# A change to a kernel

A Trainium2 kernel in raw Bass. Each change is traced through the code before it is run; then its result is given, and at the end why.

## The inputs

From the reference program:

~~~python
kernel_name = 'mk_seq_postln_d2_jaxref_r8_0b02cb'
~~~

The reference program's inputs, by name, type and shape:

~~~text
L0_attn_x: float32 [32, 256, 128]
L0_attn_W_in: float32 [256, 128]
L0_attn_conv_w: float32 [128, 4]
L0_attn_conv_b: float32 [128]
L0_attn_W_dt: float32 [128, 128]
L0_attn_b_dt: float32 [128]
L0_attn_A_log: float32 [128, 16]
L0_attn_Bp: float32 [128, 16]
L0_attn_Cp: float32 [128, 16]
L0_attn_Dp: float32 [128]
L0_attn_W_out: float32 [128, 128]
L0_ffn_w1_w: float32 [512, 128]
L0_ffn_w1_s: float32 [512]
L0_ffn_w2_w: float32 [512, 128]
L0_ffn_w2_s: float32 [512]
L0_ffn_h1_w: float32 [512, 512]
L0_ffn_h1_s: float32 [512]
L0_ffn_h2_w: float32 [512, 512]
L0_ffn_h2_s: float32 [512]
L0_ffn_w3_w: float32 [128, 512]
L0_ffn_w3_s: float32 [128]
L1_attn_Wq: float32 [128, 1024]
L1_attn_Wk: float32 [128, 1024]
L1_attn_Wv: float32 [128, 1024]
L1_attn_W_pre_th: float32 [16, 16]
L1_attn_W_post_th: float32 [16, 16]
L1_attn_mem_k: float32 [16, 4, 64]
L1_attn_mem_v: float32 [16, 4, 64]
L1_attn_head_scale_params: float32 [1, 16, 1, 1]
L1_attn_Wg: float32 [128, 1024]
L1_attn_bg: float32 [1024]
L1_attn_Wo: float32 [1024, 128]
L1_ffn_w1_w: float32 [512, 128]
L1_ffn_w1_s: float32 [512]
L1_ffn_w2_w: float32 [512, 128]
L1_ffn_w2_s: float32 [512]
L1_ffn_h1_w: float32 [512, 512]
L1_ffn_h1_s: float32 [512]
L1_ffn_h2_w: float32 [512, 512]
L1_ffn_h2_s: float32 [512]
L1_ffn_w3_w: float32 [128, 512]
L1_ffn_w3_s: float32 [128]
~~~

## The kernel

This version passes the check below. Parts that the changes do not touch are left out, as marked.

~~~python
from contextlib import ExitStack
import numpy as np
import concourse.bass as bass
from concourse import mybir
F32 = mybir.dt.float32
ALU = mybir.AluOpType
ACT = mybir.ActivationFunctionType
AXIS = mybir.AxisListType
P = 128
SEQS, SEQ = 32, 256
STATES, TAPS = 16, 4
HID = 512
HC = HID // P
HEADS, DH, MEM, TOPK = 16, 64, 4, 64
INNER = HEADS * DH
IC = INNER // P
KEYS = MEM + SEQ
# ... lines 18 to 21 left out
LN_EPS = 1e-5
# ... lines 23 to 26 left out
EXP_LN, SILU, GELU = "natural_log_exp_and_others", "silu_and_others", "gelu_and_others"
def seen_by(group):
    return MEM + QG * (group + 1)
class Room:
    def __init__(self, nc, ctx):
        self.nc, self.ctx = nc, ctx
    def sem(self, name):
        return self.ctx.enter_context(self.nc.semaphore(name))
    def sems(self, name, n):
        return [self.sem(f"{name}{i}") for i in range(n)]
    def sb(self, name, shape):
        return self.ctx.enter_context(self.nc.sbuf_tensor(name, shape, F32))
    def sbs(self, name, shape, n):
        return [self.sb(f"{name}{i}", shape) for i in range(n)]
class Root:
    STEPS = 4
    def __init__(self, sems, name):
        self.logged = sems.sem(name + "_logged")
        self.guessed = sems.sem(name + "_guessed")
        self.stepped = sems.sem(name + "_stepped")
    def act_guess(self, act, k, v, y, t):
        act.activation(t, v, ACT.Ln).then_inc(self.logged, 1)
        act.wait_ge(self.logged, k + 1)
        act.activation(y, t, ACT.Exp, scale=-0.5).then_inc(self.guessed, 1)
    def pool_step(self, pool, k, v, y, t):
        pool.wait_ge(self.guessed, k + 1)
        pool.tensor_tensor(t, y, y, ALU.mult).then_inc(self.stepped, 1)
        pool.wait_ge(self.stepped, 4 * k + 1)
        pool.tensor_tensor(t, t, v, ALU.mult).then_inc(self.stepped, 1)
        pool.wait_ge(self.stepped, 4 * k + 2)
        pool.tensor_scalar(t, t, -0.5, 1.5, ALU.mult, ALU.add).then_inc(self.stepped, 1)
# ... lines 58 to 85 stand in the diff
        k += self.base
        act.wait_ge(self.centred, k + 1)
        act.activation(self.sq[:], self.cen[:], ACT.Square).then_inc(self.squared, 1)
    def pe_var(self, pe, k, bank):
        k += self.base
        pe.wait_ge(self.squared, k + 1)
        pe.matmul(bank[:, 0:1], self.sq[:, 0:P], self.meanmat[:, 0:1], start=True, stop=True)
        pe.matmul(bank[:, 1:2], self.sq[:, P:2 * P], self.meanmat[:, 0:1], start=True, stop=True).then_inc(self.varied, 1)
    def dve_lift(self, dve, k, bank):
        k += self.base
        dve.wait_ge(self.varied, k + 1)
        dve.tensor_scalar(self.var[:], bank[:, 0:2], LN_EPS, None, ALU.add).then_inc(self.lifted, 1)
    def act_root(self, act, k):
        k += self.base
        act.wait_ge(self.lifted, k + 1)
        self.root.act_guess(act, k, self.var[:], self.rs[:], self.t[:])
    def pool_root(self, pool, k):
        k += self.base
        self.root.pool_step(pool, k, self.var[:], self.rs[:], self.t[:])
    def pe_spread(self, pe, k, bank):
        k += self.base
        pe.wait_ge(self.root.stepped, Root.STEPS * (k + 1))
        for t in range(2):
            last = pe.matmul(bank[:, t * P:(t + 1) * P], self.rs[:, t:t + 1].to_broadcast([P, P]), self.ident[:],
# ... lines 110 to 139 stand in the diff
        self.w = {k: room.sb(f"w_{self.name}{k}", shape) for k, shape in shapes.items()}
    def hidden(self, room):
        self.a, self.b = room.sb(f"{self.name}_a", [P, HC, SEQ]), room.sb(f"{self.name}_b", [P, HC, SEQ])
    def load(self, queue, d, sem):
        for k, t in self.w.items():
            queue.dma_start(t[:], d[self.name + k]).then_inc(sem, 16)
    def scale(self, k, m):
        return self.w["s"][:, k * HC + m:k * HC + m + 1]
    def pe_in(self, pe, layer, half, x, made):
        o = self.banks[layer][half]
        for m in range(2):
            c = (2 * half + m) * P
            last = pe.matmul(o[:, m * SEQ:(m + 1) * SEQ], self.w[layer][:, c:c + P], x, start=True, stop=True)
        last.then_inc(made, 1)
    def pe_w1(self, pe, half, x):
        self.pe_in(pe, "w1", half, x, self.w1_made)
    def act_silu(self, act, k, half):
# ... lines 157 to 163 left out
    def pe_w2(self, pe, half, x):
        self.pe_in(pe, "w2", half, x, self.w2_made)
    def dve_gate(self, dve, k, half):
# ... lines 167 to 175 left out
    def pe_hidden(self, pe, layer, m, src, made, ready=None):
# ... lines 177 to 184 left out
    def pe_h1(self, pe, k, m):
        k += self.base
        self.pe_hidden(pe, "h1", m, self.a, self.h1_made, (self.gated, 2 * k) if m == 0 else None)
    def act_h1(self, act, k, half):
# ... lines 189 to 195 left out
    def pe_h2(self, pe, k, m):
        k += self.base
        self.pe_hidden(pe, "h2", m, self.b, self.h2_made, (self.h1_kept, 2 * k) if m == 0 else None)
    def act_h2(self, act, k, half):
# ... lines 200 to 205 left out
        last.then_inc(self.h2_kept, 1)
    def pe_w3(self, pe, k):
        k += self.base
        o = self.banks["w3"][0]
        for c in range(HC):
            if c % 2 == 0:
                pe.wait_ge(self.h2_kept, 2 * k + c // 2 + 1)
# ... lines 213 to 222 stand in the diff
        self.d = d
        self.bank = [ctx.enter_context(nc.psum_tensor(f"bank{i}", [P, 512], F32)) for i in range(8)]
        self.x_mid = nc.dram_tensor("x_mid", [P, SEQS * SEQ], F32).ap()
        self.weights0_in, self.weights1_in = room.sem("weights0_in"), room.sem("weights1_in")
        self.ident, self.meanmat = room.sb("w_ident", [P, P]), room.sb("w_meanmat", [P, P])
        self.wq, self.wk, self.wv, self.wg = (room.sb(n, [P, INNER]) for n in ("w_wq", "w_wk", "w_wv", "w_wg"))
        self.wo = room.sb("w_wo", [P, IC, P])
        self.esel = room.sb("w_esel", [P, IC, HEADS])
        self.mask = room.sb("w_mask", [P, QG])
# ... lines 232 to 240 stand in the diff
    def load_block1(self, queue):
        parts = {"wq": self.wq, "wk": self.wk, "wv": self.wv, "wg": self.wg, "wo": self.wo, "esel": self.esel,
                 "mask": self.mask, "hv": self.hv, "mk": self.mk}
        for name, t in parts.items():
            queue.dma_start(t[:], self.d[name]).then_inc(self.weights1_in, 16)
        self.f1.load(queue, self.d, self.weights1_in)
    WEIGHTS1 = 16 * (9 + 6)
# ... lines 248 to 306 stand in the diff
        pe.wait_ge(tapped, TAPS)
# ... lines 308 to 384 stand in the diff
                act.wait_ge(delta_made, b + 1)
            if j >= ND:
# ... lines 387 to 545 stand in the diff
    scalar(nc.scalar)
    vector(nc.vector)
    gpsimd(nc.gpsimd)
    sync(nc.sync)
def attention_phase(nc, sh, ctx, out):
    d, bank, ident = sh.d, sh.bank, sh.ident
# ... lines 552 to 557 stand in the diff
    def width(g):
        return seen_by(g | 1)
    ROW = [sum(width(k) for k in range(g)) for g in range(GROUPS + 1)]
# ... lines 561 to 571 left out
    sq = room.sbs("sq", [P, 512], 2)
# ... lines 573 to 580 left out
    NXB = 3
    xb = room.sbs("xb", [P, MEM + SEQ], NXB)
    E = room.sbs("E", [P, KEYS], 4)
    W = room.sbs("W", [P, KEYS], 2)
# ... lines 585 to 594 left out
    x_loaded, y_out = sems.sems("xb_loaded", NXB), sems.sems("y_out", 2)
# ... lines 596 to 623 left out
    def seq(b):
        return 0 <= b < SEQS
# ... lines 626 to 661 left out
    def tensor(pe):
# ... lines 663 to 791 left out
        for p in range(PERIODS):
            f, r, a = p, p - 1, p - 2
            for t in range(BEATS):
# ... lines 795 to 833 left out
                if t == 25 and seq(a):
                    for half in range(2):
                        pe.wait_ge(f1.silu_made, 2 * (f1.base + a) + half + 1)
# ... lines 837 to 841 left out
                if 35 <= t < 39 and seq(a):
                    f1.pe_h2(pe, a, t - 35)
                if t == 41 and seq(a):
                    f1.pe_w3(pe, a)
# ... lines 846 to 852 stand in the diff
                if t == 48 and seq(a):
                    nd.pe_spread(pe, a, BACK[1])
                if t in (50, 51, 53, 54, 56, 57) and seq(r):
                    n = (50, 51, 53, 54, 56, 57).index(t)
                    if n == 0 and seq(a):
                        pe.wait_ge(nd.normed, nd.base + a + 1)
# ... lines 859 to 863 left out
    def scalar(act):
# ... lines 865 to 944 left out
        def g_keep(b, c2):
            act.wait_ge(g_made, IC // 2 * b + c2 + 1)
            for c in range(2):
                cc = 2 * c2 + c
                last = act.activation(gate[:, cc, :], FRONT[c2 % 2][:, c * SEQ:(c + 1) * SEQ], ACT.Tanh,
                                      bias=hh[:, IC + cc:IC + cc + 1], scale=0.5)
# ... lines 951 to 1040 left out
        for half in range(2):
# ... lines 1042 to 1261 left out
        sh = Shared(nc, ctx, d)
# ... lines 1263 to 1266 left out
def lay_out(i):
    a = {}
    as_is = lambda x: np.ascontiguousarray(np.asarray(x))
# ... lines 1270 to 1276 stand in the diff
    by_chunk = lambda x: np.asarray(x).reshape(-1, P).T
    for b in (0, 1):
        f = lambda n: np.asarray(i[f"L{b}_ffn_{n}"])
# ... lines 1280 to 1287 stand in the diff
    a["wo"] = as_is(g("Wo").reshape(IC, P, P).transpose(1, 0, 2))
    a["preT"], a["postT"] = as_is(g("W_pre_th").T), as_is(g("W_post_th").T)
    mk = g("mem_k").reshape(HEADS * MEM, DH)
    a["mk"] = np.concatenate([mk, mk], 1)
    a["mem_v"] = as_is(g("mem_v").transpose(1, 0, 2).reshape(MEM, INNER))
    scale = np.broadcast_to(g("head_scale_params").reshape(HEADS, 1), (HEADS, DH))
# ... lines 1294 to 1299 stand in the diff
        esel[DH:, c, 2 * c + 1] = 1.0
    a["esel"] = esel
    query = np.arange(P)[:, None] // HEADS
# ... lines 1303 to 1316 left out
~~~

## The check

Each version is built for the chip and then run in the instruction-level simulator with its race detector on. The run must end, and the outputs must be finite and agree with the reference within bounds. A version can fail by a data race, a semaphore race, a deadlock, NaN or inf, wrong values, a read of memory that it has not written, or a refusal by the build. The simulator fills memory that was never written with NaN and refuses most reads of bytes that still belong to an earlier tile.

## Change 1, to the kernel above

~~~diff
--- before.py
+++ after.py
@@ -58,28 +58,17 @@
         pool.wait_ge(self.stepped, 4 * k + 3)
         pool.tensor_tensor(y, y, t, ALU.mult).then_inc(self.stepped, 1)
 class Norm:
-    def __init__(self, room, sems, name, meanmat, ident, after=None):
+    def __init__(self, room, sems, name, meanmat, ident, after):
         self.cen, self.sq = room.sb(name + "_cen", [P, SEQ]), room.sb(name + "_sq", [P, SEQ])
         self.var, self.rs, self.t = (room.sb(f"{name}_{n}", [P, 2]) for n in ("var", "rs", "t"))
         self.meanmat, self.ident = meanmat, ident
-        self.base = 0
-        if after:
-            self.base = SEQS
-            self.averaged, self.centred, self.squared, self.varied = after.averaged, after.centred, after.squared, after.varied
-            self.lifted, self.spread, self.normed, self.root = after.lifted, after.spread, after.normed, after.root
-            return
-        self.averaged = sems.sem(name + "_averaged")
-        self.centred = sems.sem(name + "_centred")
-        self.squared = sems.sem(name + "_squared")
-        self.varied = sems.sem(name + "_varied")
-        self.lifted = sems.sem(name + "_lifted")
-        self.spread = sems.sem(name + "_spread")
-        self.normed = sems.sem(name + "_normed")
-        self.root = Root(sems, name)
+        self.base = SEQS
+        self.averaged, self.spread = sems.sem(name + "_averaged"), sems.sem(name + "_spread")
+        self.centred, self.squared, self.varied = after.centred, after.squared, after.varied
+        self.lifted, self.normed, self.root = after.lifted, after.normed, after.root
     def pe_mean(self, pe, bank, r):
         pe.matmul(bank[:, 0:SEQ], self.meanmat[:], r, start=True, stop=True).then_inc(self.averaged, 1)
     def dve_centre(self, dve, k, bank, r):
-        k += self.base
         dve.wait_ge(self.averaged, k + 1)
         dve.tensor_tensor(self.cen[:], r, bank[:, 0:SEQ], ALU.subtract).then_inc(self.centred, 1)
     def act_square(self, act, k):
@@ -110,30 +99,17 @@
                              start=True, stop=True)
         last.then_inc(self.spread, 1)
     def dve_finish(self, dve, k, bank, result):
-        k += self.base
         dve.wait_ge(self.spread, k + 1)
         dve.tensor_tensor(result, self.cen[:], bank[:, 0:SEQ], ALU.mult).then_inc(self.normed, 1)
 class Ffn:
-    def __init__(self, room, sems, name, banks, after=None):
+    def __init__(self, room, sems, name, banks):
         self.name = name
         self.banks = banks
-        self.base = 0
-        if after:
-            self.base = SEQS
-            self.w1_made, self.silu_made, self.w2_made, self.gated = after.w1_made, after.silu_made, after.w2_made, after.gated
-            self.h1_made, self.h1_kept, self.h2_made, self.h2_kept = after.h1_made, after.h1_kept, after.h2_made, after.h2_kept
-            self.w3_made, self.added = after.w3_made, after.added
-            return
-        self.w1_made = sems.sem(name + "_w1_made")
-        self.silu_made = sems.sem(name + "_silu_made")
-        self.w2_made = sems.sem(name + "_w2_made")
-        self.gated = sems.sem(name + "_gated")
-        self.h1_made = sems.sem(name + "_h1_made")
-        self.h1_kept = sems.sem(name + "_h1_kept")
-        self.h2_made = sems.sem(name + "_h2_made")
-        self.h2_kept = sems.sem(name + "_h2_kept")
-        self.w3_made = sems.sem(name + "_w3_made")
-        self.added = sems.sem(name + "_added")
+        self.base = SEQS
+        self.w3_made, self.added = sems.sem(name + "_w3_made"), sems.sem(name + "_added")
+    def follow(self, before):
+        self.w1_made, self.silu_made, self.w2_made, self.gated = before.w1_made, before.silu_made, before.w2_made, before.gated
+        self.h1_made, self.h1_kept, self.h2_made, self.h2_kept = before.h1_made, before.h1_kept, before.h2_made, before.h2_kept
     def weigh(self, room):
         shapes = {"w1": [P, HID], "w2": [P, HID], "h1": [P, HC, HID], "h2": [P, HC, HID], "w3": [P, HC, P],
                   "s": [P, 4 * HC + 1]}
@@ -213,10 +189,125 @@
             last = pe.matmul(o[:, 0:SEQ], self.w["w3"][:, c, :], self.a[:, c, :], start=c == 0, stop=c == HC - 1)
         last.then_inc(self.w3_made, 1)
     def dve_add(self, dve, k, x, r):
-        k += self.base
         dve.wait_ge(self.w3_made, k + 1)
         dve.scalar_tensor_tensor(out=r, in0=self.banks["w3"][0][:, 0:SEQ], scalar=self.w["s"][:, 4 * HC:4 * HC + 1], in1=x,
                                  op0=ALU.mult, op1=ALU.add).then_inc(self.added, 1)
+class WideNorm:
+    def __init__(self, room, sems, name, bank, meanmat):
+        self.bank, self.meanmat = bank, meanmat
+        self.sq, self.var, self.rs, self.t = (room.sb(f"{name}_{n}", [P, SEQ]) for n in ("sq", "var", "rs", "t"))
+        self.centred = sems.sem(name + "_centred")
+        self.squared = sems.sem(name + "_squared")
+        self.varied = sems.sem(name + "_varied")
+        self.lifted = sems.sem(name + "_lifted")
+        self.normed = sems.sem(name + "_normed")
+        self.root = Root(sems, name)
+    def act_square(self, act, k):
+        act.wait_ge(self.centred, k + 1)
+        act.activation(self.sq[:], self.bank[:, 0:SEQ], ACT.Square).then_inc(self.squared, 1)
+    def pe_var(self, pe, k):
+        pe.wait_ge(self.squared, k + 1)
+        pe.matmul(self.bank[:, SEQ:2 * SEQ], self.meanmat[:], self.sq[:], start=True, stop=True).then_inc(self.varied, 1)
+    def dve_lift(self, dve, k):
+        dve.wait_ge(self.varied, k + 1)
+        dve.tensor_scalar(self.var[:], self.bank[:, SEQ:2 * SEQ], LN_EPS, None, ALU.add).then_inc(self.lifted, 1)
+    def act_log(self, act, k):
+        act.wait_ge(self.lifted, k + 1)
+        act.activation(self.t[:], self.var[:], ACT.Ln).then_inc(self.root.logged, 1)
+    def act_guess(self, act, k):
+        act.wait_ge(self.root.logged, k + 1)
+        act.activation(self.rs[:], self.t[:], ACT.Exp, scale=-0.5).then_inc(self.root.guessed, 1)
+    def pool_root(self, pool, k):
+        self.root.pool_step(pool, k, self.var[:], self.rs[:], self.t[:])
+    def dve_finish(self, dve, k, result):
+        dve.wait_ge(self.root.stepped, Root.STEPS * (k + 1))
+        dve.tensor_tensor(result, self.bank[:, 0:SEQ], self.rs[:], ALU.mult).then_inc(self.normed, 1)
+class Feed:
+    def __init__(self, room, sems, banks):
+        self.A, self.B, self.C, self.D, self.E = banks
+        shapes = {"w1": [P, HID], "w2": [P, HID], "h1": [P, HC, HID], "h2": [P, HC, HID], "w3": [P, HID], "rows": [P, 4, HID],
+                  "s3": [P, 1]}
+        self.w = {k: room.sb("w_f0" + k, shape) for k, shape in shapes.items()}
+        self.w3c, self.cen3 = room.sb("w3c", [P, HC, P]), room.sb("cen3", [P, P])
+        self.a, self.b, self.c = (room.sb(f"f0_{n}", [P, HC, SEQ]) for n in ("a", "b", "c"))
+        self.scaled = sems.sem("f0_scaled")
+        self.w1_made, self.silu_made = sems.sem("f0_w1_made"), sems.sem("f0_silu_made")
+        self.w2_made, self.gated = sems.sem("f0_w2_made"), sems.sem("f0_gated")
+        self.h1_made, self.h1_kept = sems.sem("f0_h1_made"), sems.sem("f0_h1_kept")
+        self.h2_made, self.h2_kept = sems.sem("f0_h2_made"), sems.sem("f0_h2_kept")
+    LOADS = 7
+    def load(self, queue, d, sem):
+        for k, t in self.w.items():
+            queue.dma_start(t[:], d["f0" + k]).then_inc(sem, 16)
+    def pool_scale(self, pool):
+        rows = self.w["rows"]
+        for n, k in enumerate(("w1", "w2")):
+            pool.tensor_tensor(self.w[k][:], self.w[k][:], rows[:, n, :], ALU.mult).then_inc(self.scaled, 1)
+        for n, k in enumerate(("h1", "h2")):
+            by_out = rows[:, 2 + n, :].unsqueeze(1).to_broadcast([P, HC, HID])
+            pool.tensor_tensor(self.w[k][:], self.w[k][:], by_out, ALU.mult).then_inc(self.scaled, 1)
+    def pe_in(self, pe, layer, half, o, x, made):
+        for m in range(2):
+            c = (2 * half + m) * P
+            last = pe.matmul(o[:, m * SEQ:(m + 1) * SEQ], self.w[layer][:, c:c + P], x, start=True, stop=True)
+        last.then_inc(made, 1)
+    def pe_w1(self, pe, n, half, x):
+        if n and half == 0:
+            pe.wait_ge(self.gated, 2 * n)
+        if n and half:
+            pe.wait_ge(self.h1_kept, 2 * n - 1)
+        self.pe_in(pe, "w1", half, (self.C, self.D)[half], x, self.w1_made)
+    def act_silu(self, act, n, half):
+        act.wait_ge(self.w1_made, 2 * n + half + 1)
+        if n and half == 0:
+            act.wait_ge(self.h1_made, 2 * n)
+        o = (self.C, self.D)[half]
+        act.activation(self.a[:, 2 * half:2 * half + 2, :].rearrange("p c t -> p (c t)"), o[:], ACT.Silu).then_inc(self.silu_made, 1)
+    def pe_w2(self, pe, n, half, x):
+        if n and half == 0:
+            pe.wait_ge(self.h1_kept, 2 * n)
+        if half:
+            pe.wait_ge(self.silu_made, 2 * n + 1)
+        self.pe_in(pe, "w2", half, (self.E, self.C)[half], x, self.w2_made)
+    def dve_gate(self, dve, n, half):
+        dve.wait_ge(self.silu_made, 2 * n + half + 1)
+        dve.wait_ge(self.w2_made, 2 * n + half + 1)
+        view = self.a[:, 2 * half:2 * half + 2, :].rearrange("p c t -> p (c t)")
+        dve.tensor_tensor(view, (self.E, self.C)[half][:], view, ALU.mult).then_inc(self.gated, 1)
+    def pe_hidden(self, pe, layer, m, o, src, made):
+        for c in range(HC):
+            last = pe.matmul(o[:, (m % 2) * SEQ:(m % 2 + 1) * SEQ], self.w[layer][:, c, m * P:(m + 1) * P], src[:, c, :],
+                             start=c == 0, stop=c == HC - 1)
+        if m % 2:
+            last.then_inc(made, 1)
+    def pe_h1(self, pe, n, m):
+        if m == 0:
+            pe.wait_ge(self.silu_made, 2 * n + 2)
+            pe.wait_ge(self.gated, 2 * n + 2)
+        self.pe_hidden(pe, "h1", m, (self.D, self.E)[m // 2], self.a, self.h1_made)
+    def act_h1(self, act, n, half):
+        act.wait_ge(self.h1_made, 2 * n + half + 1)
+        if n and half == 0:
+            act.wait_ge(self.h2_made, 2 * n)
+        view = self.b[:, 2 * half:2 * half + 2, :].rearrange("p c t -> p (c t)")
+        act.activation(view, (self.D, self.E)[half][:], ACT.Gelu).then_inc(self.h1_kept, 1)
+    def pe_h2(self, pe, n, m):
+        if m == 0:
+            pe.wait_ge(self.h1_kept, 2 * n + 2)
+            if n:
+                pe.wait_ge(self.h2_kept, 2 * n)
+        self.pe_hidden(pe, "h2", m, (self.A, self.B)[m // 2], self.b, self.h2_made)
+    def act_h2(self, act, n, half, read):
+        act.wait_ge(self.h2_made, 2 * n + half + 1)
+        if n and half == 0:
+            act.wait_ge(read, n)
+        view = self.c[:, 2 * half:2 * half + 2, :].rearrange("p c t -> p (c t)")
+        act.activation(view, (self.A, self.B)[half][:], ACT.Gelu).then_inc(self.h2_kept, 1)
+    def pe_w3(self, pe, n, o):
+        for c in range(HC):
+            if c % 2 == 0:
+                pe.wait_ge(self.h2_kept, 2 * n + c // 2 + 1)
+            pe.matmul(o[:, 0:SEQ], self.w3c[:, c, :], self.c[:, c, :], start=c == 0, stop=False)
 class Shared:
     def __init__(self, nc, ctx, d):
         room = self.room = Room(nc, ctx)
@@ -232,9 +323,7 @@
         self.hv = room.sb("w_hv", [P, 2 * IC])
         self.mk = room.sb("w_mk", [HEADS * MEM, 2 * DH])
         bank = self.bank
-        self.f0 = Ffn(room, room, "f0", {"w1": [bank[2], bank[3]], "w2": [bank[4], bank[2]], "h1": [bank[3], bank[4]],
-                                         "h2": [bank[2], bank[3]], "w3": [bank[4]]})
-        self.f1 = Ffn(room, room, "f1", {k: bank[6:8] for k in ("w1", "w2", "h1", "h2", "w3")}, self.f0)
+        self.f1 = Ffn(room, room, "f1", {k: bank[6:8] for k in ("w1", "w2", "h1", "h2", "w3")})
         self.f1.weigh(room)
         self.mid_out = room.sems("mid_out", 2)
         self.mixed_end = [room.sem(f"mixer_{e}_end") for e in ("pe", "act", "dve", "pool")]
@@ -248,59 +337,54 @@
 def mixer_phase(nc, sh, ctx):
     d, bank, ident = sh.d, sh.bank, sh.ident
     sems, room = sh.room, Room(nc, ctx)
-    w_in, w_res, w_dt, w_out = (room.sb("w_" + n, [P, P]) for n in ("w_in", "w_resT", "w_dtT", "w_outT"))
-    vec, ssm = room.sb("w_vec", [P, 7]), room.sb("w_ssm", [P, 3 * STATES])
-    f0 = sh.f0
-    f0.weigh(room)
-    f0.hidden(room)
-    WEIGHTS0 = 16 * (2 + 6 + 6)
+    w_in, w_res, w_dt, w_out = (room.sb("w_" + n, [P, P]) for n in ("w_in", "w_resT", "w_dtT", "w_out"))
+    vec, ssm, cenmat = room.sb("w_vec", [P, 7]), room.sb("w_ssm", [P, 3 * STATES]), room.sb("w_cenmat", [P, P])
+    FBANK = bank[0]
+    f0 = sh.f0 = Feed(room, sems, bank[3:8])
+    WEIGHTS0 = 16 * (9 + Feed.LOADS)
     conv_b, b_dt, Dp = vec[:, 4:5], vec[:, 5:6], vec[:, 6:7]
-    conv_d, w_conv = room.sb("conv_d", [P, TAPS, P]), room.sb("w_conv", [P, TAPS, P])
+    conv_d, w_conv, w_outc = room.sb("conv_d", [P, TAPS, P]), room.sb("w_conv", [P, TAPS, P]), room.sb("w_outc", [P, P])
     neg_a, bc = room.sb("neg_a", [P, STATES]), room.sb("bc", [P, STATES])
-    mix_d = room.sb("mix_d", [P, STATES, P])
-    part_y = room.sbs("part_y", [P, SEQ], 2)
-    NX, ND = 4, 8
+    NX, ND, NH = 4, 20, 4
     x_in = room.sbs("x_in", [P, 4 + SEQ], NX)
-    xc, delta, dx = (room.sbs(n, [P, SEQ], 2) for n in ("xc", "delta", "dx"))
+    xc, delta, dx, y = (room.sbs(n, [P, SEQ], 2) for n in ("xc", "delta", "dx", "y"))
     sres = room.sbs("sres", [P, SEQ], 3)
-    va, e_, u, lu, rl = (room.sb("sp_" + n, [P, SEQ]) for n in ("va", "e", "u", "lu", "rl"))
-    dA, hs = room.sbs("dA", [P, SEQ], ND), room.sbs("hs", [P, SEQ], ND)
+    va, e_, u, err, lu, rl = (room.sb("sp_" + n, [P, SEQ]) for n in ("va", "e", "u", "err", "lu", "rl"))
+    dA, hs = room.sbs("dA", [P, SEQ], ND), room.sbs("hs", [P, SEQ], NH)
     z = room.sb("z", [P, SEQ])
-    r0, r1 = room.sb("r0", [P, SEQ]), room.sb("r1", [P, SEQ])
-    x_a, x_b = room.sbs("x_a", [P, SEQ], 2), room.sbs("x_b", [P, SEQ], 2)
-    na = sh.na = Norm(room, sems, "na", sh.meanmat, ident)
-    nb = sh.nb = Norm(room, sems, "nb", sh.meanmat, ident)
+    x_a, x_b = room.sbs("x_a", [P, SEQ], 3), room.sbs("x_b", [P, SEQ], 2)
+    na = sh.na = WideNorm(room, sems, "na", bank[1], sh.meanmat)
+    nb = sh.nb = WideNorm(room, sems, "nb", bank[2], sh.meanmat)
     x_loaded = sems.sems("x_loaded", NX)
     padded, tapped, folded, conv_ready = (sems.sem(n) for n in ("padded", "tapped", "folded", "conv_ready"))
+    out_folded, out_ready, w3_folded, w3_ready = (sems.sem(n) for n in ("out_folded", "out_ready", "w3_folded", "w3_ready"))
     a_made, const_made = sems.sem("a_made"), sems.sem("const_made")
     conved, xc_made, sres_made, dt_made = (sems.sem(n) for n in ("conved", "xc_made", "sres_made", "dt_made"))
-    absed, exped, logged = sems.sem("absed"), sems.sem("sp_exped"), sems.sem("sp_logged")
+    absed, rectified, exped, logged = (sems.sem(n) for n in ("absed", "rectified", "sp_exped", "sp_logged"))
     plus_made, erred, parted, dx_made = (sems.sem(n) for n in ("plus_made", "erred", "parted", "dx_made"))
-    delta_made = sems.sem("delta_made")
-    decayed, scanned, summed, y_parted = (sems.sem(n) for n in ("decayed", "scanned", "summed", "y_parted"))
-    y_made, z_made, projected, r0_made = (sems.sem(n) for n in ("y_made", "z_made", "projected", "r0_made"))
-    YBANK, FBANK, OBANK, LBANK = bank[0:2], bank[5], bank[6], bank[7]
-    ON_DVE = [s for s in range(STATES) if s % 3 == 2]
-    ON_PE = [s for s in range(STATES) if s % 3 != 2]
-    PARTS = 1 + len(ON_DVE)
-    PERIODS = SEQS + 4
+    delta_made, y_begun = sems.sem("delta_made"), sems.sem("y_begun")
+    decayed, scanned, summed, z_made = (sems.sem(n) for n in ("decayed", "scanned", "summed", "z_made"))
+    PERIODS = SEQS + 5
+    ABS, LOG_B, SQUARE_A, LOG_SP, LOG_A = 2, 5, 8, 8, 12
+    Z, LIFT_B, RL, GATE, END_B, LIFT_A, DELTA, END_A = 1, 0, 3, 6, 11, 8, 10, 14
+    VAR_A = 1
     def seq(b):
         return 0 <= b < SEQS
     def sync(sp):
-        for name, t in (("ident", ident), ("meanmat", sh.meanmat), ("w_in", w_in), ("w_resT", w_res), ("w_dtT", w_dt),
-                        ("w_outT", w_out), ("vec", vec), ("ssm", ssm)):
+        for name, t in (("w_in", w_in), ("ident", ident), ("vec", vec), ("ssm", ssm), ("w_resT", w_res), ("w_dtT", w_dt),
+                        ("w_out", w_out), ("cenmat", cenmat), ("meanmat", sh.meanmat)):
             sp.dma_start(t[:], d[name]).then_inc(sh.weights0_in, 16)
         f0.load(sp, d, sh.weights0_in)
         for p in range(-1, PERIODS):
             if seq(p + 1):
                 b = p + 1
                 if b >= NX:
-                    sp.wait_ge(r0_made, b - NX + 1)
+                    sp.wait_ge(na.centred, b - NX + 1)
                 sp.dma_start(x_in[b % NX][:, 4:], d["xT"][:, b * SEQ:(b + 1) * SEQ]).then_inc(x_loaded[b % NX], 16)
             if p == 1:
                 sh.load_block1(sp)
-            if seq(p - 4):
-                b = p - 4
+            if seq(p - 5):
+                b = p - 5
                 sp.wait_ge(nb.normed, b + 1)
                 sp.dma_start(sh.x_mid[:, b * SEQ:(b + 1) * SEQ], x_b[b % 2][:]).then_inc(sh.mid_out[b % 2], 16)
     def tensor(pe):
@@ -308,77 +392,66 @@
         for k in range(TAPS):
             last = pe.matmul(bank[0][:, k * P:(k + 1) * P], w_in[:], conv_d[:, k, :], start=True, stop=True)
         last.then_inc(folded, 1)
+        pe.matmul(bank[1][:, 0:P], w_out[:], cenmat[:], start=True, stop=True).then_inc(out_folded, 1)
         pe.wait_ge(const_made, 3)
+        for c in range(HC):
+            last = pe.matmul(bank[2][:, c * P:(c + 1) * P], f0.w["w3"][:, c * P:(c + 1) * P], f0.cen3[:], start=True, stop=True)
+        last.then_inc(w3_folded, 1)
         pe.wait_ge(conv_ready, 1)
         pe.wait_ge(padded, 1)
-        def mix(b, s):
-            pe.wait_ge(scanned, b * STATES + s + 1)
-            if s == 0 and b >= 2:
-                pe.wait_ge(z_made, b - 1)
-            pe.matmul(YBANK[b % 2][:, 0:SEQ], mix_d[:, s, :], hs[(b * STATES + s) % ND][:], start=s == 0, stop=False).then_inc(summed, 1)
-        def mix_end(b):
-            pe.wait_ge(y_parted, PARTS * (b + 1))
-            pe.matmul(YBANK[b % 2][:, 0:SEQ], ident[:], part_y[b % 2][:], start=False, stop=True).then_inc(y_made, 1)
+        pe.wait_ge(out_ready, 1)
+        pe.wait_ge(w3_ready, 1)
+        pe.wait_ge(f0.scaled, 4)
         for p in range(PERIODS):
-            f, s_, o, n, l = p, p - 1, p - 2, p - 3, p - 4
-            for t in range(STATES):
-                if t == 0 and seq(o):
-                    mix(o, STATES - 1)
-                if t == 1 and seq(o):
-                    mix_end(o)
-                if t == 0 and seq(l):
-                    pe.wait_ge(f0.added, l + 1)
-                    nb.pe_mean(pe, LBANK, r1[:])
-                if t == 0 and seq(n):
-                    pe.wait_ge(na.normed, n + 1)
-                    f0.pe_w1(pe, 0, x_a[n % 2][:])
-                    f0.pe_w1(pe, 1, x_a[n % 2][:])
-                if t == 1 and seq(f):
-                    x = x_in[f % NX]
-                    pe.wait_ge(x_loaded[f % NX], 16 * (f // NX + 1))
-                    if f:
-                        pe.wait_ge(parted, f)
-                    for k in range(TAPS):
-                        pe.matmul(FBANK[:, 0:SEQ], w_conv[:, k, :], x[:, 1 + k:1 + k + SEQ], start=k == 0, stop=k == TAPS - 1)
-                    pe.matmul(FBANK[:, SEQ:2 * SEQ], w_res[:], x[:, 4:], start=True, stop=True).then_inc(conved, 1)
-                if t == 2 and seq(n):
-                    if n:
-                        pe.wait_ge(f0.added, n)
-                    f0.pe_w2(pe, 0, x_a[n % 2][:])
-                    pe.wait_ge(f0.silu_made, 2 * n + 1)
-                    f0.pe_w2(pe, 1, x_a[n % 2][:])
-                if t == 3 and seq(f):
+            f, o, n, m, l = p, p - 2, p - 3, p - 4, p - 5
+            if seq(f):
+                x = x_in[f % NX]
+                pe.wait_ge(x_loaded[f % NX], 16 * (f // NX + 1))
+                if f:
+                    pe.wait_ge(absed, f)
+                    pe.wait_ge(rectified, f)
+                for k in range(TAPS):
+                    pe.matmul(FBANK[:, 0:SEQ], w_conv[:, k, :], x[:, 1 + k:1 + k + SEQ], start=k == 0, stop=k == TAPS - 1)
+                pe.matmul(FBANK[:, SEQ:2 * SEQ], w_res[:], x[:, 4:], start=True, stop=True).then_inc(conved, 1)
+            if seq(n):
+                pe.wait_ge(na.normed, n + 1)
+                f0.pe_w1(pe, n, 0, x_a[n % 3][:])
+            if seq(l):
+                if l:
+                    pe.wait_ge(nb.normed, l)
+                f0.pe_w3(pe, l, nb.bank)
+                pe.matmul(nb.bank[:, 0:SEQ], cenmat[:], x_a[l % 3][:], start=False, stop=True).then_inc(nb.centred, 1)
+            if seq(n):
+                f0.pe_w1(pe, n, 1, x_a[n % 3][:])
+            for k in range(HC):
+                if seq(m):
+                    f0.pe_h2(pe, m, k)
+                if k == 1 and seq(l):
+                    nb.pe_var(pe, l)
+                if k == 1 and seq(f):
                     pe.wait_ge(sres_made, f + 1)
                     pe.matmul(FBANK[:, 0:SEQ], w_dt[:], xc[f % 2][:], start=True, stop=True).then_inc(dt_made, 1)
-                if t == 3 and seq(o):
-                    pe.wait_ge(z_made, o + 1)
-                    pe.matmul(OBANK[:, 0:SEQ], w_out[:], z[:], start=True, stop=True).then_inc(projected, 1)
-                if t == 4 and seq(l):
-                    nb.pe_var(pe, l, LBANK)
-                if 4 <= t < 8 and seq(n):
-                    f0.pe_h1(pe, n, t - 4)
-                if t == 5 and seq(o):
-                    pe.wait_ge(r0_made, o + 1)
-                    na.pe_mean(pe, OBANK, r0[:])
-                if t == 8 and seq(l):
-                    nb.pe_spread(pe, l, LBANK)
-                if t == 8 and seq(o):
-                    na.pe_var(pe, o, OBANK)
-                if 9 <= t < 13 and seq(n):
-                    f0.pe_h2(pe, n, t - 9)
-                if t == 13 and seq(o):
-                    na.pe_spread(pe, o, OBANK)
-                if t == 14 and seq(n):
-                    f0.pe_w3(pe, n)
-                if seq(s_) and t and t - 1 in ON_PE:
-                    mix(s_, t - 1)
+            if seq(n):
+                f0.pe_w2(pe, n, 0, x_a[n % 3][:])
+                f0.pe_w2(pe, n, 1, x_a[n % 3][:])
+            if seq(o):
+                pe.wait_ge(z_made, o + 1)
+                if o:
+                    pe.wait_ge(na.normed, o)
+                pe.matmul(na.bank[:, 0:SEQ], w_outc[:], z[:], start=True, stop=False)
+                pe.matmul(na.bank[:, 0:SEQ], cenmat[:], x_in[o % NX][:, 4:], start=False, stop=True).then_inc(na.centred, 1)
+            for k in range(HC):
+                if seq(n):
+                    f0.pe_h1(pe, n, k)
+                if k == VAR_A and seq(o):
+                    na.pe_var(pe, o)
         pe.wait_ge(nb.normed, SEQS)
         pe.sem_inc(sh.mixed_end[0], 1)
     def scalar(act):
         act.wait_ge(sh.weights0_in, WEIGHTS0)
         act.preload_act_table_set(EXP_LN)
         act.activation(neg_a[:], ssm[:, 0:STATES], ACT.Exp).then_inc(a_made, 1)
-        act.wait_ge(const_made, 3)
+        act.wait_ge(const_made, 1)
         def decay(b, s):
             j = b * STATES + s
             if s == 0:
@@ -387,159 +460,166 @@
                 act.wait_ge(scanned, j - ND + 1)
             act.activation(dA[j % ND][:], delta[b % 2][:], ACT.Exp, scale=neg_a[:, s:s + 1]).then_inc(decayed, 1)
         for p in range(PERIODS):
-            f, s_, o, n, l = p, p - 1, p - 2, p - 3, p - 4
+            f, s_, o, n, m, l = p, p - 1, p - 2, p - 3, p - 4, p - 5
             act.preload_act_table_set(SILU)
-            if seq(n):
-                f0.act_silu(act, n, 0)
-                f0.act_silu(act, n, 1)
             if seq(f):
                 act.wait_ge(conved, f + 1)
                 if f >= 2:
-                    act.wait_ge(y_parted, PARTS * (f - 2) + 1)
+                    act.wait_ge(dx_made, f - 1)
+                    act.wait_ge(y_begun, f - 1)
                 if f >= 3:
                     act.wait_ge(z_made, f - 2)
                 act.activation(xc[f % 2][:], FBANK[:, 0:SEQ], ACT.Silu, bias=conv_b).then_inc(xc_made, 1)
                 act.activation(sres[f % 3][:], FBANK[:, SEQ:2 * SEQ], ACT.Silu).then_inc(sres_made, 1)
+            if seq(n):
+                f0.act_silu(act, n, 0)
+                f0.act_silu(act, n, 1)
             act.preload_act_table_set(EXP_LN)
-            for s in range(4):
+            if seq(l):
+                nb.act_square(act, l)
+            for s in range(STATES):
                 if seq(s_):
                     decay(s_, s)
-            if seq(l):
-                nb.act_square(act, l)
-            if seq(f):
-                act.wait_ge(dt_made, f + 1)
-                if f:
-                    act.wait_ge(parted, f)
-                act.activation(va[:], FBANK[:, 0:SEQ], ACT.Abs, bias=b_dt).then_inc(absed, 1)
-                act.wait_ge(absed, f + 1)
-                act.activation(e_[:], va[:], ACT.Exp, scale=-1.0).then_inc(exped, 1)
-            for s in range(4, 7):
-                if seq(s_):
-                    decay(s_, s)
-            if seq(l):
-                nb.act_root(act, l)
+                if s == ABS and seq(f):
+                    act.wait_ge(dt_made, f + 1)
+                    act.activation(va[:], FBANK[:, 0:SEQ], ACT.Abs, bias=b_dt).then_inc(absed, 1)
+                if s == ABS + 1 and seq(f):
+                    act.wait_ge(absed, f + 1)
+                    if f:
+                        act.wait_ge(erred, 2 * f)
+                    act.activation(e_[:], va[:], ACT.Exp, scale=-1.0).then_inc(exped, 1)
+                if s == LOG_B and seq(l):
+                    nb.act_log(act, l)
+                if s == LOG_B + 1 and seq(l):
+                    nb.act_guess(act, l)
+                if s == SQUARE_A and seq(o):
+                    na.act_square(act, o)
+                if s == LOG_SP and seq(f):
+                    act.wait_ge(plus_made, f + 1)
+                    act.activation(lu[:], u[:], ACT.Ln).then_inc(logged, 1)
+                if s == LOG_A and seq(o):
+                    na.act_log(act, o)
+                if s == LOG_A + 1 and seq(o):
+                    na.act_guess(act, o)
+            act.preload_act_table_set(GELU)
+            if seq(m):
+                f0.act_h2(act, m, 0, nb.centred)
+                f0.act_h2(act, m, 1, nb.centred)
             if seq(n):
-                act.preload_act_table_set(GELU)
                 f0.act_h1(act, n, 0)
                 f0.act_h1(act, n, 1)
-            if seq(o):
-                na.act_square(act, o)
-            if seq(n):
-                act.preload_act_table_set(EXP_LN)
-            for s in range(7, 12):
-                if seq(s_):
-                    decay(s_, s)
-            if seq(f):
-                act.wait_ge(plus_made, f + 1)
-                act.activation(lu[:], u[:], ACT.Ln).then_inc(logged, 1)
-            if seq(o):
-                na.act_root(act, o)
-            for s in range(12, 16):
-                if seq(s_):
-                    decay(s_, s)
-            if seq(n):
-                act.preload_act_table_set(GELU)
-                f0.act_h2(act, n, 0)
-                f0.act_h2(act, n, 1)
         act.wait_ge(nb.normed, SEQS)
         act.sem_inc(sh.mixed_end[1], 1)
     def vector(dve):
         dve.wait_ge(sh.weights0_in, WEIGHTS0)
         for k in range(TAPS):
             dve.tensor_scalar(conv_d[:, k, :], ident[:], vec[:, k:k + 1], None, ALU.mult).then_inc(tapped, 1)
-        dve.wait_ge(folded, 1)
-        dve.tensor_copy(w_conv[:].rearrange("p k n -> p (k n)"), bank[0][:]).then_inc(conv_ready, 1)
         dve.wait_ge(a_made, 1)
         dve.tensor_scalar(neg_a[:], neg_a[:], -1.0, None, ALU.mult).then_inc(const_made, 1)
         dve.tensor_tensor(bc[:], ssm[:, STATES:2 * STATES], ssm[:, 2 * STATES:3 * STATES], ALU.mult).then_inc(const_made, 1)
-        dve.wait_ge(const_made, 2)
-        for s in range(STATES):
-            last = dve.tensor_scalar(mix_d[:, s, :], ident[:], bc[:, s:s + 1], None, ALU.mult)
-        last.then_inc(const_made, 1)
+        dve.tensor_scalar(f0.cen3[:], cenmat[:], f0.w["s3"][:], None, ALU.mult).then_inc(const_made, 1)
+        dve.wait_ge(folded, 1)
+        dve.tensor_copy(w_conv[:].rearrange("p k n -> p (k n)"), bank[0][:]).then_inc(conv_ready, 1)
+        dve.wait_ge(out_folded, 1)
+        dve.tensor_copy(w_outc[:], bank[1][:, 0:P]).then_inc(out_ready, 1)
+        dve.wait_ge(w3_folded, 1)
+        dve.tensor_copy(f0.w3c[:].rearrange("p c n -> p (c n)"), bank[2][:]).then_inc(w3_ready, 1)
+        dve.wait_ge(const_made, 3)
         def scan(b, s):
             j = b * STATES + s
             if s == 0:
                 dve.wait_ge(dx_made, b + 1)
             dve.wait_ge(decayed, j + 1)
-            was = j - ND
-            if was >= 0 and was % STATES in ON_PE:
-                dve.wait_ge(summed, was // STATES * len(ON_PE) + ON_PE.index(was % STATES) + 1)
-            dve.tensor_tensor_scan(hs[j % ND][:], dA[j % ND][:], dx[b % 2][:], 0.0, ALU.mult, ALU.add).then_inc(scanned, 1)
-        def part(b, s):
-            dve.wait_ge(scanned, b * STATES + s + 1)
-            dve.wait_ge(y_parted, PARTS * b + 1 + ON_DVE.index(s))
-            dve.scalar_tensor_tensor(out=part_y[b % 2][:], in0=hs[(b * STATES + s) % ND][:], scalar=bc[:, s:s + 1],
-                                     in1=part_y[b % 2][:], op0=ALU.mult, op1=ALU.add).then_inc(y_parted, 1)
+            if j >= NH:
+                dve.wait_ge(summed, j - NH + 1)
+            dve.tensor_tensor_scan(hs[j % NH][:], dA[j % ND][:], dx[b % 2][:], 0.0, ALU.mult, ALU.add).then_inc(scanned, 1)
+        def add_up(b, s):
+            j = b * STATES + s
+            dve.wait_ge(scanned, j + 1)
+            if s == 0:
+                dve.wait_ge(y_begun, b + 1)
+            if j:
+                dve.wait_ge(summed, j)
+            dve.scalar_tensor_tensor(out=y[b % 2][:], in0=hs[j % NH][:], scalar=bc[:, s:s + 1], in1=y[b % 2][:], op0=ALU.mult,
+                                     op1=ALU.add).then_inc(summed, 1)
         for p in range(PERIODS):
-            f, s_, o, n, l = p, p - 1, p - 2, p - 3, p - 4
+            f, s_, o, n, m, l = p, p - 1, p - 2, p - 3, p - 4, p - 5
             for t in range(STATES):
-                if t == 0 and seq(s_):
-                    if s_ >= 2:
-                        dve.wait_ge(y_made, s_ - 1)
-                    dve.tensor_scalar(part_y[s_ % 2][:], xc[s_ % 2][:], Dp, None, ALU.mult).then_inc(y_parted, 1)
                 if seq(s_):
                     scan(s_, t)
-                    if t and t - 1 in ON_DVE:
-                        part(s_, t - 1)
-                if t == 1 and seq(l):
-                    nb.dve_centre(dve, l, LBANK, r1[:])
-                if t == 2 and seq(o):
-                    dve.wait_ge(y_made, o + 1)
+                if t == 0 and seq(o):
+                    add_up(o, STATES - 1)
+                if t and seq(s_):
+                    add_up(s_, t - 1)
+                if t == Z and seq(o):
+                    dve.wait_ge(summed, STATES * (o + 1))
                     if o:
-                        dve.wait_ge(projected, o)
-                    dve.tensor_tensor(z[:], YBANK[o % 2][:, 0:SEQ], sres[o % 3][:], ALU.mult).then_inc(z_made, 1)
-                if t in (3, 4) and seq(n):
-                    f0.dve_gate(dve, n, t - 3)
-                if t == 4 and seq(o):
-                    dve.wait_ge(projected, o + 1)
-                    dve.tensor_tensor(r0[:], OBANK[:, 0:SEQ], x_in[o % NX][:, 4:], ALU.add).then_inc(r0_made, 1)
-                if t == 5 and seq(f):
+                        dve.wait_ge(na.centred, o)
+                    dve.wait_ge(sres_made, o + 1)
+                    dve.tensor_tensor(z[:], y[o % 2][:], sres[o % 3][:], ALU.mult).then_inc(z_made, 1)
+                if t == LIFT_B and seq(l):
+                    nb.dve_lift(dve, l)
+                if t == RL and seq(f):
                     dve.wait_ge(absed, f + 1)
-                    dve.tensor_scalar(rl[:], FBANK[:, 0:SEQ], b_dt, 0.0, ALU.add, ALU.max)
-                    dve.wait_ge(exped, f + 1)
-                    dve.tensor_scalar(u[:], e_[:], 1.0, None, ALU.add).then_inc(plus_made, 1)
-                if t == 5 and seq(l):
-                    nb.dve_lift(dve, l, LBANK)
-                if t == 6 and seq(o):
-                    na.dve_centre(dve, o, OBANK, r0[:])
-                if t == 6 and seq(f):
-                    dve.wait_ge(plus_made, f + 1)
-                    dve.scalar_tensor_tensor(out=va[:], in0=u[:], scalar=1.0, in1=e_[:], op0=ALU.subtract,
-                                             op1=ALU.subtract).then_inc(erred, 1)
-                if t == 7 and seq(f):
-                    dve.wait_ge(erred, f + 1)
-                    dve.tensor_tensor(rl[:], rl[:], va[:], ALU.subtract).then_inc(parted, 1)
-                if t == 9 and seq(l):
+                    if f:
+                        dve.wait_ge(delta_made, f)
+                    dve.tensor_scalar(rl[:], FBANK[:, 0:SEQ], b_dt, 0.0, ALU.add, ALU.max).then_inc(rectified, 1)
+                if t == GATE and seq(n):
+                    f0.dve_gate(dve, n, 0)
+                if t == GATE + 1 and seq(n):
+                    f0.dve_gate(dve, n, 1)
+                if t == END_B and seq(l):
                     if l >= 2:
                         dve.wait_ge(sh.mid_out[l % 2], 16 * (l // 2))
-                    nb.dve_finish(dve, l, LBANK, x_b[l % 2][:])
-                if t == 9 and seq(o):
-                    na.dve_lift(dve, o, OBANK)
-                if t == 12 and seq(f):
+                    nb.dve_finish(dve, l, x_b[l % 2][:])
+                if t == LIFT_A and seq(o):
+                    na.dve_lift(dve, o)
+                if t == DELTA and seq(f):
                     dve.wait_ge(parted, f + 1)
                     dve.wait_ge(logged, f + 1)
                     if f >= 2:
                         dve.wait_ge(decayed, STATES * (f - 1))
                     dve.tensor_tensor(delta[f % 2][:], rl[:], lu[:], ALU.add).then_inc(delta_made, 1)
-                if t == 13 and seq(f):
+                if t == DELTA + 1 and seq(f):
                     dve.wait_ge(delta_made, f + 1)
                     dve.wait_ge(xc_made, f + 1)
+                    if f >= 2:
+                        dve.wait_ge(scanned, STATES * (f - 1))
                     dve.tensor_tensor(dx[f % 2][:], delta[f % 2][:], xc[f % 2][:], ALU.mult).then_inc(dx_made, 1)
-                if t == 14 and seq(o):
-                    na.dve_finish(dve, o, OBANK, x_a[o % 2][:])
-                if t == 15 and seq(n):
-                    f0.dve_add(dve, n, x_a[n % 2][:], r1[:])
+                if t == END_A and seq(o):
+                    if o >= 3:
+                        dve.wait_ge(nb.centred, o - 2)
+                    na.dve_finish(dve, o, x_a[o % 3][:])
         dve.wait_ge(nb.normed, SEQS)
         dve.sem_inc(sh.mixed_end[2], 1)
     def gpsimd(pool):
         for k in range(NX):
             last = pool.memset(x_in[k][:, 0:4], 0.0)
         last.then_inc(padded, 1)
+        pool.wait_ge(sh.weights0_in, WEIGHTS0)
+        f0.pool_scale(pool)
         for p in range(PERIODS):
-            if seq(p - 4):
-                nb.pool_root(pool, p - 4)
-            if seq(p - 2):
-                na.pool_root(pool, p - 2)
+            f, o, l = p, p - 2, p - 5
+            if seq(f):
+                if f >= 2:
+                    pool.wait_ge(z_made, f - 1)
+                pool.wait_ge(xc_made, f + 1)
+                pool.tensor_scalar(y[f % 2][:], xc[f % 2][:], Dp, 1.0, ALU.mult, ALU.mult).then_inc(y_begun, 1)
+                pool.wait_ge(exped, f + 1)
+                if f:
+                    pool.wait_ge(logged, f)
+                pool.tensor_scalar(u[:], e_[:], 1.0, 1.0, ALU.add, ALU.mult).then_inc(plus_made, 1)
+                pool.wait_ge(plus_made, f + 1)
+                pool.tensor_scalar(err[:], u[:], 1.0, 1.0, ALU.subtract, ALU.mult).then_inc(erred, 1)
+                pool.wait_ge(erred, 2 * f + 1)
+                pool.tensor_tensor(err[:], err[:], e_[:], ALU.subtract).then_inc(erred, 1)
+                pool.wait_ge(erred, 2 * f + 2)
+                pool.wait_ge(rectified, f + 1)
+                pool.tensor_tensor(rl[:], rl[:], err[:], ALU.subtract).then_inc(parted, 1)
+            if seq(l):
+                nb.pool_root(pool, l)
+            if seq(o):
+                na.pool_root(pool, o)
         pool.wait_ge(nb.normed, SEQS)
         pool.sem_inc(sh.mixed_end[3], 1)
     tensor(nc.tensor)
@@ -552,6 +632,7 @@
     sems, room = sh.room, Room(nc, ctx)
     f1 = sh.f1
     f1.hidden(room)
+    f1.follow(sh.f0)
     SLOT, PERIODS, KM = 8, SEQS + 2, HEADS * MEM
     BEATS = QUADS * SLOT
     pre, post = room.sb("pre", [P, P]), room.sb("post", [P, P])
@@ -846,7 +927,7 @@
                 if 40 <= t < 48 and seq(f):
                     score(f, 1, 2 * (t - 40))
                 if t == 43 and seq(a):
-                    pe.wait_ge(f1.added, f1.base + a + 1)
+                    pe.wait_ge(f1.added, a + 1)
                     nd.pe_mean(pe, BACK[1], r3[:])
                 if t == 45 and seq(a):
                     nd.pe_var(pe, a, BACK[1])
@@ -1270,7 +1351,7 @@
     a["xT"] = as_is(np.asarray(i["L0_attn_x"]).reshape(SEQS * SEQ, P).T)
     w_in = np.asarray(i["L0_attn_W_in"])
     a["w_in"], a["w_resT"] = as_is(w_in[:P]), as_is(w_in[P:].T)
-    a["w_dtT"], a["w_outT"] = as_is(np.asarray(i["L0_attn_W_dt"]).T), as_is(np.asarray(i["L0_attn_W_out"]).T)
+    a["w_dtT"], a["w_out"] = as_is(np.asarray(i["L0_attn_W_dt"]).T), as_is(i["L0_attn_W_out"])
     col = lambda n: np.asarray(i[n]).reshape(-1, 1)
     a["vec"] = np.concatenate([np.asarray(i["L0_attn_conv_w"]), col("L0_attn_conv_b"), col("L0_attn_b_dt"), col("L0_attn_Dp")], 1)
     a["ssm"] = np.concatenate([np.asarray(i[f"L0_attn_{n}"]) for n in ("A_log", "Bp", "Cp")], 1)
@@ -1280,8 +1361,13 @@
         a[f"f{b}w1"], a[f"f{b}w2"] = as_is(f("w1_w").T), as_is(f("w2_w").T)
         for n in ("h1", "h2"):
             a[f"f{b}{n}"] = as_is(f(n + "_w").T.reshape(HC, P, HID).transpose(1, 0, 2))
-        a[f"f{b}w3"] = as_is(f("w3_w").T.reshape(HC, P, P).transpose(1, 0, 2))
-        a[f"f{b}s"] = np.concatenate([by_chunk(f(n + "_s")) for n in ("w1", "w2", "h1", "h2", "w3")], 1)
+        if b == 0:
+            a["f0w3"], a["f0s3"] = as_is(f("w3_w")), as_is(f("w3_s").reshape(P, 1))
+            rows = np.stack([f(n + "_s") for n in ("w1", "w2", "h1", "h2")])
+            a["f0rows"] = as_is(np.broadcast_to(rows, (P, 4, HID)))
+        else:
+            a["f1w3"] = as_is(f("w3_w").T.reshape(HC, P, P).transpose(1, 0, 2))
+            a["f1s"] = np.concatenate([by_chunk(f(n + "_s")) for n in ("w1", "w2", "h1", "h2", "w3")], 1)
     g = lambda n: np.asarray(i[f"L1_attn_{n}"])
     for n in ("q", "k", "v", "g"):
         a["w" + n] = as_is(g("W" + n))
@@ -1294,6 +1380,7 @@
     a["hv"] = np.concatenate([by_chunk(as_is(scale)), by_chunk(g("bg"))], 1)
     a["ident"] = np.eye(P, dtype=np.float32)
     a["meanmat"] = np.full((P, P), 1.0 / P, np.float32)
+    a["cenmat"] = a["ident"] - a["meanmat"]
     esel = np.zeros((P, IC, HEADS), np.float32)
     for c in range(IC):
         esel[:DH, c, 2 * c] = 1.0
~~~

### Trace

1. Hunks in order.
- `Norm`: always follows another norm, `base = SEQS`. It owns new `averaged` and `spread`, whose waits drop the base.
- `Ffn`: owns `w3_made` and `added`; eight semaphores are borrowed in `follow`.
- New `WideNorm`: centred data in `bank[:, 0:SEQ]`, variance in `bank[:, SEQ:]`, [P, SEQ] scratch.
- New `Feed`: banks 3..7 as A..E, buffers a/b/c, weights scaled on Pool, `w3c`, `cen3`.
- Mixer buffers: ND 20, NH 4, `x_a` 3, `y` 2, `err`, `cenmat`, `w_outc`.
- Mixer sync, PE, ACT, DVE and Pool programs rewritten, PERIODS = 37.
- Attention: `f1.follow(sh.f0)` and `f1.added, a + 1`.
- `lay_out`: `w_out`, `f0w3`, `f0s3`, `f0rows`, `cenmat`.

2. Attention counts. After the mixer, does every borrowed semaphore hold base times its step? `nb.centred` gets one PE increment per l, so 32; `squared`, `varied`, `lifted`, `normed` get 32; `stepped` gets 4 per k, 128. `Norm.pe_spread` waits 4*(32+k+1). `Feed` posts two per sequence on each of its eight (`if m % 2: last.then_inc(made, 1)` gives two for h1 and h2), so 64 = 2*base. `averaged`, `spread`, `w3_made` and `added` start at 0 and the printed waits are `k + 1` or `a + 1`. Hidden `Ffn` lines could name `added` or `w3_made` with a base; they are left out and nothing rests on them.

3. Space, per partition. Shared: about 45,200 bytes (weights of block 1, f1's 22,596). Mixer: Feed 30,724 + 2,560 + 12,288 = 45,572; dA 20,480; hs 4,096; two WideNorms 8,192; the remainder about 35,200. Total about 159,000, against roughly 208 KiB usable in the Trainium skill's page on SBUF. It fits.

4. Prologue. PE waits `tapped` 4, writes bank 0, then bank 1, waits `const_made` 3, writes bank 2. DVE gives `const_made` three times before it waits `folded`, `out_folded` and `w3_folded`. The first of the three needs `a_made`, which ACT gives after weights alone. No cycle. `weights0_in` receives 9 + 7 DMAs, and `WEIGHTS0 = 16 * (9 + Feed.LOADS)` agrees. ACT waits only `const_made` 1: the first increment is neg_a's, and DVE's queue is strict FIFO. PE waits all three copies and `f0.scaled` 4 before period 0 reuses banks or reads scaled weights.

5. Algebra. `w3c` chunk = w3_chunk^T (diag(s3) cen), used as lhsT, gives cen diag(s3) W3 c. `w_outc` = W_out^T cen, as lhsT, gives cen W_out z. `cenmat` adds the centred residual. w1, w2, h1 and h2 have outputs along the free axis, and `rows` holds the scale per output. Softplus is rl - ((u-1)-e) + ln u, as before. y = Dp*xc + sum of bc*h. Values agree.

6. FBANK (bank 0). conv writes both halves after `absed` f and `rectified` f. ACT reads both, dt overwrites cols 0:256 after `sres_made` f+1, ACT Abs reads after `dt_made`, DVE rl reads after `absed`. The two readers and the writer never overlap.

7. Norm banks. For na at o=5: PE waits `na.normed` 5, opens and closes the group, ACT squares after `centred` 6, PE var after `squared` 6, DVE lift after `varied` 6, DVE finish, `normed` 6. Does var's `start=True` harm columns 0:256? The PSUM page of the Trainium skill says it clears bits and not data, and the group there is closed. For nb, w3 starts the group with `stop=False`, and cenmat follows at once in the same bank with no other start there between.

8. Feed banks at n=5. w1 half 0 to C waits `gated` 10 (DVE read C for n=4). Half 1 to D waits `h1_kept` 9 (ACT read D for n=4). w2 half 0 to E waits `h1_kept` 10; half 1 to C waits `silu_made` 11. h1 into D and E waits `silu_made` 12 and `gated` 12. h2 into A and B waits `h2_kept` of the sequence before. Buffers: a is rewritten after `h1_made` 2n, b after `h2_made` 2n, c after `nb.centred` m. `nb.centred` is posted by the matmul after w3, and matmuls complete in order. All close.

9. Mixer rings. hs: scan j waits `summed` j-3, posted by add_up(j-4), which precedes it on DVE. dA: decay j waits `scanned` j-19, slot j-20. y[f%2]: Pool waits `z_made` f-1, the z of f-2, and add_up(b,0) waits `y_begun` b+1. xc waits `dx_made` and `y_begun` f-1; its PE read precedes `dt_made`, already waited by ACT. sres waits `z_made` f-2. x_in load b waits `na.centred` b-3, the last reader of slot b-4. x_a[o%3] waits `nb.centred` o-2, the residual read of o-3. x_b keeps its `mid_out` wait.

10. Scratch with no direct wait: is `lu` ordered against the DVE read of f-1? In period f, ACT's decay(f-1, 0) waits `delta_made` f before LOG_SP, and delta reads lu. `err`: Pool waits `exped` f+1, which follows that same decay wait, and delta had waited `parted` f. `va`: ACT's Abs f follows its `plus_made` f wait, which needed `exped` f. `e_` waits `erred` 2f; `u` waits `logged` f; `rl` waits `delta_made` f. WideNorm's t and rs are rewritten behind `lifted`, and that lift follows a finish that waited `stepped` 4k.

11. Cycle search in a full period, p=10 (f=10, o=8, n=7, m=6, l=5). PE: conv, w1(7,0), w3(5) with `h2_kept` 12 from ACT's end of period 9, w1(7,1). ACT: xc/sres, silu 7, square nb. PE: h2(6) with nb var and dt, then w2(7). DVE t=0: scan and add_up, lift nb after var; t=1: z. PE: out(8). ACT s=2 Abs, s=5 nb log (lift was t=0), s=8 square na. DVE t=3 rl, t=6,7 gates after w2. PE: h1(7), then na var after k=1, needing gates and ACT s=8. DVE t=8 lift needs that; scan 8 needs decay 8, which ACT issues before square. ACT s=8 Ln needs Pool's `plus_made`, from `exped` at s=3. DVE t=10 needs `parted` (rl at t=3) and `logged`. t=11 needs nb's Pool root, from s=6. ACT s=12,13, Pool root na, DVE t=14. ACT ends with h2(6), h1(7). No edge goes backwards.

12. Ends. p=1: add_up(0,0) runs at t=1, and o=-1 skips z. p=36: l=31, w3 needs `h2_kept` 64, from period 35; finish gives `nb.normed` 32, which every engine's tail waits for. Sync at p=36 stores slot 1. Whether attention waits for that last store before x_b's bytes are reused is in omitted lines.

13. Legality. Pool's new operands are all SBUF; its scalars are a [P,1] pointer or immediates; the broadcast is an input with step 0. DVE takes one PSUM input per instruction. ACT's Square and Abs are cheap fillers in the Trainium skill's ScalarE page, so EXP_LN serves them. Tensor and semaphore names shown are unique.

14. Weighing. No fault is established. The riskiest new access is the write of `x_a[o % 3]` while w3's residual matmul still needs the slot; `dve.wait_ge(nb.centred, o - 2)` closes it, and PE posts that count earlier in the same period. Remaining risk is in the omitted waits of attention. The forecast is a pass.

Verdict before the run: it passes the check (chance of passing: 84 in 100).

### Result

The version passed the check.

## Why change 1 passed

A near version failed with a data race:

~~~text
PsumBankConflict: PSUM bank conflict (core 0): Activation READ(bank0) and the earlier DVE READ(bank0) both use PSUM bank 0, partitions 0-31, and nothing orders them: the earlier instruction is DVE instruction #11 and engine Activation is only synchronized with DVE instructions through #10.
[cut]
~~~

From that version to this one:

~~~diff
--- before.py
+++ after.py
@@ -70,5 +70,4 @@
         pe.matmul(bank[:, 0:SEQ], self.meanmat[:], r, start=True, stop=True).then_inc(self.averaged, 1)
     def dve_centre(self, dve, k, bank, r):
-        k += self.base
         dve.wait_ge(self.averaged, k + 1)
         dve.tensor_tensor(self.cen[:], r, bank[:, 0:SEQ], ALU.subtract).then_inc(self.centred, 1)
@@ -101,5 +100,4 @@
         last.then_inc(self.spread, 1)
     def dve_finish(self, dve, k, bank, result):
-        k += self.base
         dve.wait_ge(self.spread, k + 1)
         dve.tensor_tensor(result, self.cen[:], bank[:, 0:SEQ], ALU.mult).then_inc(self.normed, 1)
@@ -192,5 +190,4 @@
         last.then_inc(self.w3_made, 1)
     def dve_add(self, dve, k, x, r):
-        k += self.base
         dve.wait_ge(self.w3_made, k + 1)
         dve.scalar_tensor_tensor(out=r, in0=self.banks["w3"][0][:, 0:SEQ], scalar=self.w["s"][:, 4 * HC:4 * HC + 1], in1=x,
@@ -564,5 +561,5 @@
                     nb.dve_lift(dve, l)
                 if t == RL and seq(f):
-                    dve.wait_ge(dt_made, f + 1)
+                    dve.wait_ge(absed, f + 1)
                     if f:
                         dve.wait_ge(delta_made, f)
@@ -931,5 +928,5 @@
                     score(f, 1, 2 * (t - 40))
                 if t == 43 and seq(a):
-                    pe.wait_ge(f1.added, f1.base + a + 1)
+                    pe.wait_ge(f1.added, a + 1)
                     nd.pe_mean(pe, BACK[1], r3[:])
                 if t == 45 and seq(a):
~~~

The easiest place to break is bank 0 (`FBANK`). After the dt matmul, ACT's Abs reads `FBANK[:, 0:SEQ]` and DVE's `rl` instruction reads the same columns.

The near version let DVE start on `dt_made`, the count ACT also waits for, so nothing ordered the two reads. This version has DVE wait `dve.wait_ge(absed, f + 1)`, which Abs posts on completion. PE's waits on `absed` f and `rectified` f then keep the next conv matmuls, and the ACT reads behind `conved`, after both readers.

The message reports Activation READ against DVE READ of bank 0, with DVE instruction #11. Counting from 1 without waits, the DVE prologue has ten instructions: four taps, `neg_a`, `bc`, `cen3` and three copies. #11 is therefore likely `rl` of f = 0. ACT's knowledge through #10 fits PE's wait on `w3_ready`, passed on through `dt_made`. The Activation instruction has no printed id; it is likely Abs.

The deciding rule is in the message and in the PSUM page of the Trainium skill: two different engines may not access one bank and quadrant at once, reads against reads included. The page measured that as a hardware error on trn2; neither version was run on a chip.

The trace in hindsight. The forecast was right. Step 6 decided it: "DVE rl reads after `absed`" is the order the near version lacked, although step 14 named the `x_a` slot as the riskiest access instead.

Step 13 is false in "ACT's Square and Abs are cheap fillers": the ScalarE page's filler list names relu, copy, identity and abs, not Square. That page does not place Square in `EXP_LN`.

The counts in steps 3, 8, 9, 11 and 12 recount correctly. Steps 2 and 12 left open the hidden `Ffn` waits and attention's wait for the last `x_mid` store; the pass settles both for the simulator.

To carry over. When work on one PSUM bank is split between ACT and DVE, check that the second reader waits for the first reader's completion and not merely for the matmul that feeds both.
